# A change to a kernel

A Trainium2 kernel in Tile for eight cores. Each change is traced through the code before it is run; then its result is given, and at the end why.

## The inputs

From the reference program:

~~~python
kernel_name = 'mk_seq_postln_d1_jaxref_r8_d91f28'
~~~

The reference program's inputs, by name, type and shape, before any split over the cores:

~~~text
L0_attn_x: bfloat16 [8, 512, 256]
L0_attn_w_qkv: bfloat16 [256, 768]
L0_attn_w_out: bfloat16 [256, 256]
L0_ffn_gate_w: bfloat16 [16, 256]
L0_ffn_gate_b: bfloat16 [16]
L0_ffn_w1: bfloat16 [16, 176, 256]
L0_ffn_b1: bfloat16 [16, 176]
L0_ffn_w2: bfloat16 [16, 256, 176]
L0_ffn_b2: bfloat16 [16, 256]
L0_ffn_w3: bfloat16 [16, 176, 256]
L0_ffn_b3: bfloat16 [16, 176]
L0_ffn_ws1: bfloat16 [352, 256]
L0_ffn_bs1: bfloat16 [352]
L0_ffn_ws2: bfloat16 [256, 352]
L0_ffn_bs2: bfloat16 [256]
L0_ffn_ws3: bfloat16 [352, 256]
L0_ffn_bs3: bfloat16 [352]
~~~

## The kernel

This version passes the check below.

~~~python
import concourse.bass as bass
import concourse.tile as tile
from concourse import mybir
BF = mybir.dt.bfloat16
F32 = mybir.dt.float32
FH = mybir.dt.float16
AF = mybir.ActivationFunctionType
ALU = mybir.AluOpType
AX = mybir.AxisListType
NT = 25
def input_shard_spec():
    return {"L0_attn_x": (("core_a", "core_b", "hbm"), None, None)}
def kernel(tc, ins, outs):
    nc = tc.nc
    x2 = ins["L0_attn_x"][:, :, :].rearrange("a s d -> (a s) d")
    out = outs[0]
    PE, DVE, ACT, POOL, SP = nc.tensor, nc.vector, nc.scalar, nc.gpsimd, nc.sync
    with tc.sbuf_pool(name="const", bufs=1) as cp, tc.sbuf_pool(name="work", bufs=2) as wk, \
            tc.tile_pool(name="dr", bufs=1, space=bass.MemoryType.DRAM) as dp, \
            tc.psum_pool(name="ps", bufs=1) as ps:
        xT = cp.tile([128, 2, 512], BF, name="xT")
        wq = cp.tile([128, 2, 768], BF, name="wq")
        SP.dma_start_transpose(out=xT[:], in_=x2)
        wqd = ins["L0_attn_w_qkv"][:, :].rearrange("(k p) c -> p k c", p=128)
        ACT.dma_start(out=wq[:, :, 0:512], in_=wqd[:, :, 0:512])
        ACT.dma_start(out=wq[:, :, 512:768], in_=wqd[:, :, 512:768])
        wo = cp.tile([128, 2, 256], BF, name="wo")
        ACT.dma_start(out=wo[:], in_=ins["L0_attn_w_out"][:, :].rearrange("(k p) c -> p k c", p=128))
        bn = cp.tile([128, 128], BF, name="bn")
        b2a = cp.tile([17, 256], BF, name="b2a")
        gb = cp.tile([128, 16], BF, name="gb")
        gwT = cp.tile([128, 2, 16], BF, name="gwT")
        w1T = cp.tile([128, 2, 3168], BF, name="w1T")
        w3T = cp.tile([128, 2, 3168], BF, name="w3T")
        w2T = cp.tile([128, NT, 2, 128], BF, name="w2T")
        w2n = [cp.tile([128, 3200], BF, name=f"w2n{i}") for i in range(2)]
        wz = cp.tile([128, 512], BF, name="wz")
        DVE.memset(wz[:], 0.0)
        wh = cp.tile([128, 240], FH, name="wh")
        DVE.memset(wh[:], 0.0)
        DVE.memset(bn[:], 0.0)
        for dt in range(2):
            DVE.memset(w2n[dt][:, 3168:3200], 0.0)
        SP.dma_start_transpose(out=gwT[:], in_=ins["L0_ffn_gate_w"][:, :])
        SP.dma_start_transpose(out=w1T[:, :, 0:2816], in_=ins["L0_ffn_w1"][:, :, :].rearrange("e h d -> (e h) d"))
        SP.dma_start_transpose(out=w3T[:, :, 0:2816], in_=ins["L0_ffn_w3"][:, :, :].rearrange("e h d -> (e h) d"))
        SP.dma_start_transpose(out=w1T[:, :, 2816:3168], in_=ins["L0_ffn_ws1"][:, :])
        SP.dma_start_transpose(out=w3T[:, :, 2816:3168], in_=ins["L0_ffn_ws3"][:, :])
        for dt in range(2):
            ds = slice(dt * 128, dt * 128 + 128)
            SP.dma_start(out=w2n[dt][:, 2816:3168], in_=ins["L0_ffn_ws2"][ds, :])
            SP.dma_start(out=w2n[dt][:, 0:2816].rearrange("p (e h) -> p e h", e=16),
                         in_=ins["L0_ffn_w2"][:, ds, :].rearrange("e d h -> d e h"))
        for dt in range(2):
            SP.dma_start_transpose(out=w2T[:, :, dt, :], in_=w2n[dt][:])
        pm = cp.tile([128, 2], F32, name="pm")
        pz = cp.tile([128, 4], F32, name="pz")
        POOL.memset(pz[:], 1.0)
        POOL.affine_select(pz[:], pz[:], [[-32, 4]], ALU.is_ge, 0.0, base=0, channel_multiplier=1)
        POOL.affine_select(pz[:], pz[:], [[32, 4]], ALU.is_ge, 0.0, base=15, channel_multiplier=-1)
        POOL.tensor_tensor(pz[:, 0:2], pz[:, 0:2], pz[:, 2:4], op=ALU.add)
        POOL.tensor_tensor(pm[:, 0:1], pz[:, 0:1], pz[:, 1:2], op=ALU.add)
        POOL.tensor_scalar(pm[:, 1:2], pm[:, 0:1], -1.0, 1.0, op0=ALU.mult, op1=ALU.add)
        ident = cp.tile([128, 128], BF, name="ident")
        POOL.memset(ident[:], 1.0)
        POOL.affine_select(ident[:], ident[:], [[1, 128]], ALU.is_equal, 0.0, base=0, channel_multiplier=-1)
        warm = cp.tile([128, 1], F32, name="warm")
        ACT.activation(warm[:], wz[:, 0:1], AF.Exp)
        mhalf = cp.tile([128, 2], F32, name="mhalf")
        POOL.memset(mhalf[:], -0.5)
        for r0, bm, bs in ((0, "L0_ffn_b1", "L0_ffn_bs1"), (32, "L0_ffn_b3", "L0_ffn_bs3")):
            POOL.dma_start(out=bn[r0:r0 + 22, :], in_=ins[bm][:, :].flatten().rearrange("(t p) -> t p", p=128))
            POOL.dma_start(out=bn[r0 + 22:r0 + 24, :], in_=ins[bs][0:256].rearrange("(t p) -> t p", p=128))
            POOL.dma_start(out=bn[r0 + 24:r0 + 25, 0:96], in_=ins[bs][256:352].rearrange("(t p) -> t p", p=96))
        POOL.dma_start(out=gb[:], in_=ins["L0_ffn_gate_b"][:].partition_broadcast(128))
        POOL.dma_start(out=b2a[0:16, :], in_=ins["L0_ffn_b2"][:, :])
        POOL.dma_start(out=b2a[16:17, :], in_=ins["L0_ffn_bs2"][:].rearrange("(o d) -> o d", o=1))
        cmask = cp.tile([128, 128], BF, name="cmask")
        POOL.memset(cmask[:], 0.0)
        POOL.affine_select(cmask[:], cmask[:], [[-1, 128]], ALU.is_ge, -1e30, base=0, channel_multiplier=1)
        idh = cp.tile([128, 128], FH, name="idh")
        idf = cp.tile([128, 128], F32, name="idf")
        id2 = cp.tile([128, 2, 256], BF, name="id2")
        def identities():
            DVE.tensor_scalar(gwT[:], gwT[:], 0.5, None, op0=ALU.mult)
            DVE.memset(id2[:], 0.0)
            DVE.tensor_copy(idh[:], ident[:])
            DVE.tensor_copy(idf[:], ident[:])
            for k in range(2):
                DVE.tensor_copy(id2[:, k, k * 128:k * 128 + 128], ident[:])
        qT = [cp.tile([128, 2, 256], FH, name=f"qT{i}") for i in range(2)]
        kT = [[cp.tile([128, 2, 256], FH, name=f"kT{i}{par}") for i in range(2)] for par in range(2)]
        vaug = cp.tile([128, 4, 16, 17], FH, name="vaug")
        DVE.memset(vaug[:, :, :, 16:17], 1.0)
        chunks = [(0, 2), (2, 1), (3, 1)]
        NC = len(chunks)
        x1T = [cp.tile([128, 2, 128 * k], BF, name=f"x1T{c}") for c, (_, k) in enumerate(chunks)]
        cwT = [cp.tile([17, 128 * k], BF, name=f"cwT{c}") for c, (_, k) in enumerate(chunks)]
        cB = [cp.tile([128, 22, 128 * k], BF, name=f"cB{c}") for c, (_, k) in enumerate(chunks)]
        mine = [cp.tile([128, 256 * k + 2 * (c == 0)], BF, name=f"mine{c}") for c, (_, k) in enumerate(chunks)]
        every = [cp.tile([128, 8, 256 * k + 2 * (c == 0)], BF, name=f"every{c}") for c, (_, k) in enumerate(chunks)]
        bT = cp.tile([128, 64], F32, name="bT")
        ok = cp.tile([128, 4, 16], F32, name="ok")
        ones = cp.tile([128, 1], F32, name="ones")
        POOL.memset(ones[:], 1.0)
        bh = cp.tile([128, 32], F32, name="bh")
        def kk(hf):
            cs = slice(hf * 256, hf * 256 + 256)
            p = ps.tile([128, 2, 256], F32, name="pk", tag="m")
            for mt in range(2):
                for k in range(2):
                    PE.matmul(p[:, mt, :], lhsT=wq[:, k, 256 + mt * 128:256 + mt * 128 + 128], rhs=xT[:, k, cs],
                              start=(k == 0), stop=(k == 1))
            for par in range(2):
                DVE.tensor_scalar(kT[par][hf][:], p[:], pm[:, par:par + 1], None, op0=ALU.mult)
        def qq(hf):
            cs = slice(hf * 256, hf * 256 + 256)
            p = ps.tile([128, 2, 256], F32, name="pq", tag="h", bufs=2)
            for mt in range(2):
                for k in range(2):
                    PE.matmul(p[:, mt, :], lhsT=wq[:, k, mt * 128:mt * 128 + 128], rhs=xT[:, k, cs],
                              start=(k == 0), stop=(k == 1))
            if hf == 0:
                ACT.activation(qT[hf][:], p[:], AF.Copy)
            else:
                DVE.tensor_copy(qT[hf][:], p[:])
        def vv(hf):
            p = ps.tile([128, 2, 256], F32, name="qv", tag="h", bufs=2)
            for s in range(2):
                j = hf * 2 + s
                for k in range(2):
                    PE.matmul(p[:, s, :], lhsT=xT[:, k, j * 128:j * 128 + 128], rhs=wq[:, k, 512:768],
                              start=(k == 0), stop=(k == 1))
            DVE.tensor_copy(vaug[:, hf * 2:hf * 2 + 2, :, 0:16], p[:].rearrange("p s (h d) -> p s h d", d=16))
        def biases():
            bps = ps.tile([128, 64], BF, name="bps", tag="m")
            PE.transpose(bps[:], bn[0:64, :], ident[0:64, 0:64])
            DVE.tensor_copy(bT[:], bps[:])
            DVE.tensor_scalar(bh[:], bps[:, 0:32], 0.5, None, op0=ALU.mult)
        units = []
        for j in range(4):
            nh = (4, 2, 1, 1)[j]
            for a in range(4 // nh):
                for rp in (0, 2):
                    hs = [[8 * mt + 2 * r + par for mt in range(2) for par in range(2)][a * nh:a * nh + nh] for r in (rp, rp + 1)]
                    units.append((j, hs))
        def score(unit, sp):
            j, hs = unit
            w, nh = (j + 1) * 128, len(hs[0])
            st = sp.tile([128, 2, 512], F32, name="st", tag="st", bufs=2)
            for gi in range(nh):
                for i in range(j + 1):
                    for s in range(2):
                        h = hs[s][gi]
                        r = (h % 8) // 2
                        c = gi * w + i * 128
                        PE.matmul(st[:, s, c:c + 128], lhsT=kT[h % 2][i // 2][r * 32:r * 32 + 32, h // 8, (i % 2) * 128:(i % 2) * 128 + 128],
                                  rhs=qT[j // 2][r * 32:r * 32 + 32, h // 8, (j % 2) * 128:(j % 2) * 128 + 128], start=True, stop=True,
                                  tile_position=(r * 32, 0))
            pt = wk.tile([128, 2, 512], FH, name="pt", bufs=4)
            lexp[0] = ACT.activation(pt[:, :, 0:nh * w], st[:, :, 0:nh * w], AF.Exp, scale=0.25)
            dv = pt[:, :, 0:nh * w].rearrange("p s (g w) -> p s g w", g=nh)[:, :, :, j * 128:j * 128 + 128]
            lsel[0] = POOL.affine_select(dv, dv, [[0, 2], [0, nh], [1, 128]], ALU.is_ge, 0.0, base=0, channel_multiplier=-1)
            return pt
        def values(unit, pt, ob, warm, first):
            j, hs = unit
            for i in range(warm):
                PE.matmul(ob[:, 272:512], lhsT=pt[:, 0, 0:128], rhs=wh[:, 0:240], start=(first and i == 0), stop=True, skip_group_check=True)
            o = ob[:, 0:272].rearrange("p (h d) -> p h d", d=17)
            w = (j + 1) * 128
            for s in range(2):
                for gi, h in enumerate(hs[s]):
                    for i in range(j + 1):
                        c = gi * w + i * 128
                        PE.matmul(o[:, h, :], lhsT=pt[:, s, c:c + 128], rhs=vaug[:, i, h, :], start=(i == 0), stop=(i == j))
        def post(j, ob, check=True):
            o = ob[:, 0:272].rearrange("p (h d) -> p h d", d=17)
            if check:
                lo = wk.tile([128, 16], F32, name="lo")
                DVE.tensor_scalar(lo[:], o[:, :, 16], SUM_LO, None, op0=ALU.is_ge)
                DVE.scalar_tensor_tensor(ok[:, j, :], o[:, :, 16], SUM_HI, lo[:], op0=ALU.is_le, op1=ALU.mult)
                if j == 3:
                    okn = wk.tile([128, 1], F32, name="okn")
                    DVE.tensor_reduce(okn[:], ok[:].rearrange("p j h -> p (j h)"), axis=AX.X, op=ALU.add)
                    DVE.tensor_copy(mine[0][:, 512:514], okn[:].to_broadcast([128, 2]))
            rs = wk.tile([128, 16], F32, name="rs")
            DVE.reciprocal(rs[:], o[:, :, 16])
            att = wk.tile([128, 256], FH, name="att")
            DVE.tensor_tensor(att[:].rearrange("p (h d) -> p h d", d=16), o[:, :, 0:16],
                              rs[:].unsqueeze(2).to_broadcast([128, 16, 16]), op=ALU.mult)
            c = max(i for i in range(NC) if chunks[i][0] <= j)
            tt = j - chunks[c][0]
            pt_ = ("m", "h", "m", "m")[j]
            tsl = slice(j * 128, j * 128 + 128)
            csl = slice(tt * 128, tt * 128 + 128)
            ap_ = ps.tile([128, 2, 128], FH, name="ap_", tag=pt_, bufs=1 + (pt_ == "h"))
            for k in range(2):
                PE.transpose(ap_[:, k, :], att[:, k * 128:k * 128 + 128], idh[:])
            attT = wk.tile([128, 2, 128], FH, name="attT")
            DVE.tensor_copy(attT[:], ap_[:])
            r1 = ps.tile([128, 256], F32, name="r1", tag=pt_, bufs=1 + (pt_ == "h"))
            for k in range(2):
                PE.matmul(r1[:], lhsT=xT[:, k, tsl], rhs=id2[:, k, :], start=(k == 0), stop=False)
            for k in range(2):
                PE.matmul(r1[:], lhsT=attT[:, k, :], rhs=wo[:, k, :], start=False, stop=(k == 1))
            st6 = wk.tile([128, 6], F32, name="st6")
            mv = wk.tile([128, 2], F32, name="mv")
            DVE.bn_stats(st6[:], r1[:])
            DVE.bn_aggr(mv[:], st6[:])
            DVE.tensor_scalar(mv[:, 1:2], mv[:, 1:2], 1e-5, None, op0=ALU.add)
            POOL.tensor_tensor(mv[:, 1:2], mv[:, 1:2], mhalf[:, 0:1], op=ALU.pow)
            x1 = wk.tile([128, 256], F32, name="x1")
            DVE.tensor_scalar(x1[:], r1[:], mv[:, 0:1], mv[:, 1:2], op0=ALU.subtract, op1=ALU.mult)
            xp = ps.tile([128, 2, 128], F32, name="xp", tag=pt_, bufs=1 + (pt_ == "h"))
            for k in range(2):
                PE.transpose(xp[:, k, :], x1[:, k * 128:k * 128 + 128], idf[:])
            DVE.tensor_copy(x1T[c][:, :, csl], xp[:])
            xlo = wk.tile([128, 2, 128], BF, name="xlo")
            DVE.tensor_tensor(xlo[:], xp[:], x1T[c][:, :, csl], op=ALU.subtract)
            gs = ps.tile([128, 16], F32, name="gs", tag=pt_, bufs=1 + (pt_ == "h"))
            for k in range(2):
                PE.matmul(gs[:], lhsT=x1T[c][:, k, csl], rhs=gwT[:, k, :], start=(k == 0), stop=False)
            for k in range(2):
                PE.matmul(gs[:], lhsT=xlo[:, k, :], rhs=gwT[:, k, :], start=False, stop=(k == 1))
            gm = wk.tile([128, 1], F32, name="gm")
            DVE.tensor_reduce(gm[:], gs[:], axis=AX.X, op=ALU.max, negate=True)
            pr = wk.tile([128, 16], F32, name="pr")
            sm = wk.tile([128, 1], F32, name="sm")
            th = wk.tile([128, 16], F32, name="th")
            ACT.activation(th[:], gs[:], AF.Tanh, bias=gm[:])
            DVE.tensor_scalar(pr[:], th[:], -1.0, 1.0, op0=ALU.mult, op1=ALU.add)
            DVE.reciprocal(pr[:], pr[:])
            DVE.scalar_tensor_tensor(pr[:], th[:], 1.0, pr[:], op0=ALU.add, op1=ALU.mult, accum_out=sm[:])
            DVE.reciprocal(sm[:], sm[:])
            DVE.tensor_scalar(pr[:], pr[:], sm[:], None, op0=ALU.mult)
            bi = wk.tile([128, 16], F32, name="bi")
            DVE.tensor_tensor(bi[:], pr[:], gb[:], op=ALU.add)
            t8 = wk.tile([128, 8], F32, name="t8")
            DVE.max(out=t8[:], in_=bi[:])
            cw = wk.tile([128, 17], F32, name="cw")
            POOL.memset(cw[:, 16:17], 1.0)
            DVE.scalar_tensor_tensor(cw[:, 0:16], bi[:], t8[:, 5:6], pr[:], op0=ALU.is_ge, op1=ALU.mult)
            cps = ps.tile([17, 128], F32, name="cps", tag=pt_, bufs=1 + (pt_ == "h"))
            PE.transpose(cps[:], cw[:], idf[:])
            DVE.tensor_copy(cwT[c][:, tt * 128:tt * 128 + 128], cps[:])
            if tt == chunks[c][1] - 1:
                spread(c)
        def spread(c):
            W = 128 * chunks[c][1]
            cd = dp.tile([176, W], BF, name=f"cd{c}")
            SP.dma_start(out=cd[:].rearrange("(e m) s -> e m s", m=11),
                         in_=cwT[c][0:16, :].unsqueeze(1).to_broadcast([16, 11, W]))
            for q in range(8):
                SP.dma_start(out=cB[c][q * 16:q * 16 + 16, :, :],
                             in_=cd[:].rearrange("(t q) s -> q t s", q=8)[q].partition_broadcast(16))
        order = [22, 23, 24] + list(range(22))
        ybank = {}
        def up(c, n, h, tanh):
            t = order[n]
            M = 96 if t == 24 else 128
            W = 128 * chunks[c][1]
            for s, wT in ((0, w1T), (1, w3T)):
                for k in range(2):
                    PE.matmul(h[0:M, s, 0:W], lhsT=wT[:, k, t * 128:t * 128 + M], rhs=x1T[c][:, k, :],
                              start=(k == 0), stop=(k == 1))
            g = wk.tile([128, 256], BF, name="g", bufs=14)
            a = wk.tile([128, 256], BF, name="a", bufs=4)
            u = g if t >= 22 else wk.tile([128, 256], BF, name="u", bufs=14)
            if tanh:
                v = wk.tile([128, 256], BF, name="v", bufs=2)
                ACT.activation(a[0:M, 0:W], h[0:M, 0, 0:W], AF.Tanh, bias=bh[0:M, t:t + 1], scale=0.5)
                DVE.tensor_scalar(a[0:M, 0:W], a[0:M, 0:W], 0.5, 0.5, op0=ALU.mult, op1=ALU.add)
                DVE.scalar_tensor_tensor(v[0:M, 0:W], h[0:M, 0, 0:W], bT[0:M, t:t + 1], a[0:M, 0:W], op0=ALU.add, op1=ALU.mult)
                a = v
            else:
                i_act = ACT.activation(a[0:M, 0:W], h[0:M, 0, 0:W], AF.Silu, bias=bT[0:M, t:t + 1])
                if lexp[0] is not None:
                    tc.add_manual_dep(i_act.ins, lexp[0].ins.name, mybir.DependencyInfo(
                        mybir.DependencyClass.NoSync, mybir.DependencyReason.DATA), reason="act table")
                    lexp[0] = None
            DVE.scalar_tensor_tensor(u[0:M, 0:W], h[0:M, 1, 0:W], bT[0:M, 32 + t:33 + t], a[0:M, 0:W], op0=ALU.add, op1=ALU.mult)
            if t < 22:
                (POOL if c > 0 and n % 2 else DVE).tensor_tensor(g[:, 0:W], u[:, 0:W], cB[c][:, t, :], op=ALU.mult)
            return (c, n, t, M, g)
        def down(c, n, t, M, g):
            K = chunks[c][1]
            if n == 0:
                ybank[c] = (ypool[0] if c % 2 == 0 else ps).tile([128, 512], F32, name="y", tag="yo"[c % 2])
            y = ybank[c][:].rearrange("p (t d) -> p t d", t=2)
            if n == 0:
                for tt in range(K):
                    ts = slice(tt * 128, tt * 128 + 128)
                    PE.matmul(y[:, tt, :], lhsT=cwT[c][:, ts], rhs=b2a[:], start=(tt == 0), stop=False, skip_group_check=True)
                    for k in range(2):
                        PE.matmul(y[:, tt, :], lhsT=x1T[c][:, k, ts], rhs=id2[:, k, :], start=False, stop=False,
                                  skip_group_check=True)
            for tt in range(K):
                PE.matmul(y[:, tt, :], lhsT=g[0:M, tt * 128:tt * 128 + 128],
                          rhs=w2T[0:M, t, :, :].rearrange("p a b -> p (a b)"), start=False, stop=(n == NT - 1),
                          skip_group_check=True)
            if n < NT - 1:
                return
            mv = wk.tile([128, 2, 2], F32, name="mvb")
            for tt in range(K):
                st6 = wk.tile([128, 6], F32, name="st6b")
                DVE.bn_stats(st6[:], y[:, tt, :])
                DVE.bn_aggr(mv[:, tt, :], st6[:])
            DVE.tensor_scalar(mv[:, 0:K, 1], mv[:, 0:K, 1], 1e-5, None, op0=ALU.add)
            POOL.tensor_tensor(mv[:, 0:K, 1], mv[:, 0:K, 1], mhalf[:, 0:K], op=ALU.pow)
            for tt in range(K):
                DVE.tensor_scalar(mine[c][:, tt * 256:tt * 256 + 256], y[:, tt, :], mv[:, tt, 0:1], mv[:, tt, 1:2], op0=ALU.subtract, op1=ALU.mult)
        SUM_LO, SUM_HI = 2.0 ** -9, 60000.0
        grp = [list(range(8))]
        def attention_max(j, xp):
            o = ps.tile([128, 512], F32, name="o", tag="o")
            w = (j + 1) * 128
            for h in range(16):
                r, mt = (h % 8) // 2, h // 8
                sn = xp.tile([128, 512], F32, name="sn", tag="sn", bufs=2)
                for i in range(j + 1):
                    PE.matmul(sn[:, i * 128:i * 128 + 128], lhsT=qT[j // 2][r * 32:r * 32 + 32, mt, (j % 2) * 128:(j % 2) * 128 + 128],
                              rhs=kT[h % 2][i // 2][r * 32:r * 32 + 32, mt, (i % 2) * 128:(i % 2) * 128 + 128], start=True, stop=(i < j),
                              tile_position=(r * 32, 0))
                PE.matmul(sn[:, j * 128:w], lhsT=ident[:], rhs=cmask[:], start=False, stop=True)
                nm = wk.tile([128, 1], F32, name="nm")
                DVE.tensor_reduce(nm[:], sn[:, 0:w], axis=AX.X, op=ALU.max, negate=True)
                DVE.tensor_scalar(nm[:], nm[:], 0.25, None, op0=ALU.mult)
                pt = wk.tile([128, 2, 512], FH, name="pt", bufs=4)
                ACT.activation(pt[:, 0, 0:w], sn[:, 0:w], AF.Exp, scale=0.25, bias=nm[:])
                tp = xp.tile([128, 512], FH, name="tp", tag="tp")
                for i in range(j + 1):
                    PE.transpose(tp[:, i * 128:i * 128 + 128], pt[:, 0, i * 128:i * 128 + 128], idh[:])
                DVE.tensor_copy(pt[:, 1, 0:w], tp[:, 0:w])
                for i in range(j + 1):
                    PE.matmul(o[:, h * 17:h * 17 + 17], lhsT=pt[:, 1, i * 128:i * 128 + 128], rhs=vaug[:, i, h, :],
                              start=(i == 0), stop=(i == j))
            return o
        def redo_with_max():
            with tc.psum_pool(name="xp", bufs=1) as xp:
                for j in range(4):
                    post(j, attention_max(j, xp), check=False)
                lexp[0] = None
                ypool[0] = xp
                for c in range(NC):
                    for n in range(NT):
                        down(*up(c, n, ps.tile([128, 2, 256], F32, name="h", tag="h", bufs=2), False))
                    send(c)
        def send(c):
            with tc.collective(replica_groups=grp, shared_outs=[every[c][:]], sems=1) as cc:
                (recv,) = cc.sems
                inc = cc.remote_dma_broadcast_einops(every[c][:], mine[c][:], remote_sem=recv,
                                                     repeat="R p f -> S p R f")
                cc.wait_inc(recv, inc, acquire=[every[c][:]])
            t0, K = chunks[c]
            for tt in range(K):
                for e, r in ((SP, 0), (ACT if c == NC - 1 else SP, 4)):
                    e.dma_start(out=out[r:r + 4, (t0 + tt) * 128:(t0 + tt) * 128 + 128, :].rearrange("r p d -> p r d"),
                                in_=every[c][:, r:r + 4, tt * 256:tt * 256 + 256])
        lsel, lexp, ypool = [None], [None], [None]
        pend, o, gq = [], None, []
        todo = [(c, n) for c in range(NC) for n in range(NT)]
        UP0, TANH, WARM, POSTP = 14, 8, 2, 200
        def flush(warm=0):
            nonlocal o
            unit, pt = pend.pop(0)
            first = o is None
            if first:
                o = ps.tile([128, 512], F32, name="o", tag="o")
            values(unit, pt, o, warm, first)
            if not pend or pend[0][0][0] != unit[0]:
                with tc.high_priority(offset=POSTP):
                    post(unit[0], o)
                o = None
        sp_order = tc.manual_schedule(engines={mybir.EngineType.SP})
        sp_order.__enter__()
        with tc.psum_pool(name="sp", bufs=1) as sp:
            with tc.manual_schedule(engines={mybir.EngineType.PE, mybir.EngineType.DVE}):
                wp = ps.tile([128, 512], F32, name="wp", tag="o")
                for _ in range(7):
                    PE.matmul(wp[:], lhsT=wz[:, 0:128], rhs=wz[:], start=True, stop=True)
                kk(0)
                qq(0)
                vv(0)
                for n in range(2):
                    pend.append((units[n], score(units[n], sp)))
                kk(1)
                qq(1)
                pend.append((units[2], score(units[2], sp)))
                flush(WARM)
                vv(1)
            identities()
            for n, unit in enumerate(units):
                if n < 3:
                    continue
                pend.append((unit, score(unit, sp)))
                if n == 6:
                    biases()
                if len(pend) > 2:
                    flush(WARM if n < UP0 else 0)
                if n >= UP0 and n - UP0 < TANH:
                    c, m = todo.pop(0)
                    gq.append(up(c, m, ps.tile([128, 2, 256], F32, name="h", tag="h", bufs=2), True))
        while pend:
            flush()
        tc.hold_ready_signals(grp, lsel[0].ins)
        with tc.psum_pool(name="hp", bufs=1) as hp:
            i = 0
            ypool[0] = hp
            while todo:
                c, m = todo.pop(0)
                if i % 5 < 3:
                    h = hp.tile([128, 2, 256], F32, name="h2", tag="h2", bufs=3)
                else:
                    h = ps.tile([128, 2, 256], F32, name="h", tag="h", bufs=2)
                gq.append(up(c, m, h, c == 0 and m < TANH))
                i += 1
                for _ in range(2):
                    if len(gq) > 3:
                        q = gq.pop(0)
                        down(*q)
                        if q[1] == NT - 1:
                            send(q[0])
            for q in gq:
                down(*q)
            send(NC - 1)
            nok = wk.tile([128, 1], F32, name="nok")
            DVE.tensor_reduce(nok[:], every[0][:, :, 512], axis=AX.X, op=ALU.add)
            tot = ps.tile([1, 1], F32, name="tot", tag="m")
            PE.matmul(tot[:], lhsT=nok[:], rhs=ones[:], start=True, stop=True)
            toti = cp.tile([1, 1], mybir.dt.int32, name="toti")
            DVE.tensor_copy(toti[:], tot[:])
        good = nc.values_load(toti[0:1, 0:1], min_val=0, max_val=65536)
        with tc.If(good < 65536):
            redo_with_max()
        sp_order.__exit__(None, None, None)
~~~

## The check

Each version is built for the chip and then run in the instruction-level simulator with its race detector on. The run must end, and the outputs must be finite and agree with the reference within bounds. A version can fail by a data race, a semaphore race, a deadlock, NaN or inf, wrong values, a read of memory that it has not written, or a refusal by the build. The simulator fills memory that was never written with NaN and refuses most reads of bytes that still belong to an earlier tile. Tile gives a tile its slot at its first write; tiles of one tag take their slots in the order in which the code first writes them, while other ready work may be reordered; a deadlock over slots is found when the kernel is built. The race detector takes semaphore waits and drains, with what follows from them, as order. Queue order serves between TensorE's matmuls and transposes, except in the row-tile case below; on another engine it does not order a compute instruction's write after an earlier compute instruction's read, whatever the distance. It also counts as data races, when nothing orders them, two engines on one PSUM bank and 32-partition quadrant, reads included; two matmuls from different row tiles of one tiling mode into one bank and quadrant; and two Pool instructions in which different Q7 cores both read or both write the same 16 partitions, the cores being counted from each operand's start partition. A wait on an engine's compute instruction covers its earlier compute instructions. Most reads of SBUF or PSUM bytes last written under another tensor's name are refused, padding included.

## Change 1, to the kernel above

~~~diff
--- before.py
+++ after.py
@@ -133,7 +133,7 @@
                               start=(k == 0), stop=(k == 1))
             DVE.tensor_copy(vaug[:, hf * 2:hf * 2 + 2, :, 0:16], p[:].rearrange("p s (h d) -> p s h d", d=16))
         def biases():
-            bps = ps.tile([128, 64], BF, name="bps", tag="m")
+            bps = ps.tile([128, 64], BF, name="bps", tag="h", bufs=2)
             PE.transpose(bps[:], bn[0:64, :], ident[0:64, 0:64])
             DVE.tensor_copy(bT[:], bps[:])
             DVE.tensor_scalar(bh[:], bps[:, 0:32], 0.5, None, op0=ALU.mult)
@@ -158,7 +158,7 @@
                                   rhs=qT[j // 2][r * 32:r * 32 + 32, h // 8, (j % 2) * 128:(j % 2) * 128 + 128], start=True, stop=True,
                                   tile_position=(r * 32, 0))
             pt = wk.tile([128, 2, 512], FH, name="pt", bufs=4)
-            lexp[0] = ACT.activation(pt[:, :, 0:nh * w], st[:, :, 0:nh * w], AF.Exp, scale=0.25)
+            ACT.activation(pt[:, :, 0:nh * w], st[:, :, 0:nh * w], AF.Exp, scale=0.25)
             dv = pt[:, :, 0:nh * w].rearrange("p s (g w) -> p s g w", g=nh)[:, :, :, j * 128:j * 128 + 128]
             lsel[0] = POOL.affine_select(dv, dv, [[0, 2], [0, nh], [1, 128]], ALU.is_ge, 0.0, base=0, channel_multiplier=-1)
             return pt
@@ -188,6 +188,7 @@
             att = wk.tile([128, 256], FH, name="att")
             DVE.tensor_tensor(att[:].rearrange("p (h d) -> p h d", d=16), o[:, :, 0:16],
                               rs[:].unsqueeze(2).to_broadcast([128, 16, 16]), op=ALU.mult)
+            yield
             c = max(i for i in range(NC) if chunks[i][0] <= j)
             tt = j - chunks[c][0]
             pt_ = ("m", "h", "m", "m")[j]
@@ -198,6 +199,7 @@
                 PE.transpose(ap_[:, k, :], att[:, k * 128:k * 128 + 128], idh[:])
             attT = wk.tile([128, 2, 128], FH, name="attT")
             DVE.tensor_copy(attT[:], ap_[:])
+            yield
             r1 = ps.tile([128, 256], F32, name="r1", tag=pt_, bufs=1 + (pt_ == "h"))
             for k in range(2):
                 PE.matmul(r1[:], lhsT=xT[:, k, tsl], rhs=id2[:, k, :], start=(k == 0), stop=False)
@@ -209,14 +211,18 @@
             DVE.bn_aggr(mv[:], st6[:])
             DVE.tensor_scalar(mv[:, 1:2], mv[:, 1:2], 1e-5, None, op0=ALU.add)
             POOL.tensor_tensor(mv[:, 1:2], mv[:, 1:2], mhalf[:, 0:1], op=ALU.pow)
+            yield
+            yield
             x1 = wk.tile([128, 256], F32, name="x1")
             DVE.tensor_scalar(x1[:], r1[:], mv[:, 0:1], mv[:, 1:2], op0=ALU.subtract, op1=ALU.mult)
+            yield
             xp = ps.tile([128, 2, 128], F32, name="xp", tag=pt_, bufs=1 + (pt_ == "h"))
             for k in range(2):
                 PE.transpose(xp[:, k, :], x1[:, k * 128:k * 128 + 128], idf[:])
             DVE.tensor_copy(x1T[c][:, :, csl], xp[:])
             xlo = wk.tile([128, 2, 128], BF, name="xlo")
             DVE.tensor_tensor(xlo[:], xp[:], x1T[c][:, :, csl], op=ALU.subtract)
+            yield
             gs = ps.tile([128, 16], F32, name="gs", tag=pt_, bufs=1 + (pt_ == "h"))
             for k in range(2):
                 PE.matmul(gs[:], lhsT=x1T[c][:, k, csl], rhs=gwT[:, k, :], start=(k == 0), stop=False)
@@ -228,6 +234,8 @@
             sm = wk.tile([128, 1], F32, name="sm")
             th = wk.tile([128, 16], F32, name="th")
             ACT.activation(th[:], gs[:], AF.Tanh, bias=gm[:])
+            yield
+            yield
             DVE.tensor_scalar(pr[:], th[:], -1.0, 1.0, op0=ALU.mult, op1=ALU.add)
             DVE.reciprocal(pr[:], pr[:])
             DVE.scalar_tensor_tensor(pr[:], th[:], 1.0, pr[:], op0=ALU.add, op1=ALU.mult, accum_out=sm[:])
@@ -240,6 +248,7 @@
             cw = wk.tile([128, 17], F32, name="cw")
             POOL.memset(cw[:, 16:17], 1.0)
             DVE.scalar_tensor_tensor(cw[:, 0:16], bi[:], t8[:, 5:6], pr[:], op0=ALU.is_ge, op1=ALU.mult)
+            yield
             cps = ps.tile([17, 128], F32, name="cps", tag=pt_, bufs=1 + (pt_ == "h"))
             PE.transpose(cps[:], cw[:], idf[:])
             DVE.tensor_copy(cwT[c][:, tt * 128:tt * 128 + 128], cps[:])
@@ -263,24 +272,26 @@
                 for k in range(2):
                     PE.matmul(h[0:M, s, 0:W], lhsT=wT[:, k, t * 128:t * 128 + M], rhs=x1T[c][:, k, :],
                               start=(k == 0), stop=(k == 1))
-            g = wk.tile([128, 256], BF, name="g", bufs=14)
             a = wk.tile([128, 256], BF, name="a", bufs=4)
-            u = g if t >= 22 else wk.tile([128, 256], BF, name="u", bufs=14)
+            if tanh:
+                ACT.activation(a[0:M, 0:W], h[0:M, 0, 0:W], AF.Tanh, bias=bh[0:M, t:t + 1], scale=0.5)
+            else:
+                ACT.activation(a[0:M, 0:W], h[0:M, 0, 0:W], AF.Silu, bias=bT[0:M, t:t + 1])
+            return (c, n, t, M, W, h, a, tanh)
+        def gate(c, n, t, M, W, h, a, tanh):
             if tanh:
                 v = wk.tile([128, 256], BF, name="v", bufs=2)
-                ACT.activation(a[0:M, 0:W], h[0:M, 0, 0:W], AF.Tanh, bias=bh[0:M, t:t + 1], scale=0.5)
                 DVE.tensor_scalar(a[0:M, 0:W], a[0:M, 0:W], 0.5, 0.5, op0=ALU.mult, op1=ALU.add)
                 DVE.scalar_tensor_tensor(v[0:M, 0:W], h[0:M, 0, 0:W], bT[0:M, t:t + 1], a[0:M, 0:W], op0=ALU.add, op1=ALU.mult)
                 a = v
-            else:
-                i_act = ACT.activation(a[0:M, 0:W], h[0:M, 0, 0:W], AF.Silu, bias=bT[0:M, t:t + 1])
-                if lexp[0] is not None:
-                    tc.add_manual_dep(i_act.ins, lexp[0].ins.name, mybir.DependencyInfo(
-                        mybir.DependencyClass.NoSync, mybir.DependencyReason.DATA), reason="act table")
-                    lexp[0] = None
+            u = wk.tile([128, 256], BF, name="u", bufs=26)
             DVE.scalar_tensor_tensor(u[0:M, 0:W], h[0:M, 1, 0:W], bT[0:M, 32 + t:33 + t], a[0:M, 0:W], op0=ALU.add, op1=ALU.mult)
-            if t < 22:
-                (POOL if c > 0 and n % 2 else DVE).tensor_tensor(g[:, 0:W], u[:, 0:W], cB[c][:, t, :], op=ALU.mult)
+            return (c, n, t, M, W, u)
+        def route(c, n, t, M, W, u):
+            if t >= 22:
+                return (c, n, t, M, u)
+            g = wk.tile([128, 256], BF, name="g", bufs=8)
+            (POOL if c > 0 and n % 2 else DVE).tensor_tensor(g[:, 0:W], u[:, 0:W], cB[c][:, t, :], op=ALU.mult)
             return (c, n, t, M, g)
         def down(c, n, t, M, g):
             K = chunks[c][1]
@@ -298,8 +309,9 @@
                 PE.matmul(y[:, tt, :], lhsT=g[0:M, tt * 128:tt * 128 + 128],
                           rhs=w2T[0:M, t, :, :].rearrange("p a b -> p (a b)"), start=False, stop=(n == NT - 1),
                           skip_group_check=True)
-            if n < NT - 1:
-                return
+        def finish(c):
+            K = chunks[c][1]
+            y = ybank[c][:].rearrange("p (t d) -> p t d", t=2)
             mv = wk.tile([128, 2, 2], F32, name="mvb")
             for tt in range(K):
                 st6 = wk.tile([128, 6], F32, name="st6b")
@@ -307,8 +319,11 @@
                 DVE.bn_aggr(mv[:, tt, :], st6[:])
             DVE.tensor_scalar(mv[:, 0:K, 1], mv[:, 0:K, 1], 1e-5, None, op0=ALU.add)
             POOL.tensor_tensor(mv[:, 0:K, 1], mv[:, 0:K, 1], mhalf[:, 0:K], op=ALU.pow)
+            yield
+            yield
             for tt in range(K):
                 DVE.tensor_scalar(mine[c][:, tt * 256:tt * 256 + 256], y[:, tt, :], mv[:, tt, 0:1], mv[:, tt, 1:2], op0=ALU.subtract, op1=ALU.mult)
+            send(c)
         SUM_LO, SUM_HI = 2.0 ** -9, 60000.0
         grp = [list(range(8))]
         def attention_max(j, xp):
@@ -338,13 +353,14 @@
         def redo_with_max():
             with tc.psum_pool(name="xp", bufs=1) as xp:
                 for j in range(4):
-                    post(j, attention_max(j, xp), check=False)
-                lexp[0] = None
+                    for _ in post(j, attention_max(j, xp), check=False):
+                        pass
                 ypool[0] = xp
                 for c in range(NC):
                     for n in range(NT):
-                        down(*up(c, n, ps.tile([128, 2, 256], F32, name="h", tag="h", bufs=2), False))
-                    send(c)
+                        down(*route(*gate(*up(c, n, ps.tile([128, 2, 256], F32, name="h", tag="h", bufs=2), False))))
+                    for _ in finish(c):
+                        pass
         def send(c):
             with tc.collective(replica_groups=grp, shared_outs=[every[c][:]], sems=1) as cc:
                 (recv,) = cc.sems
@@ -356,10 +372,16 @@
                 for e, r in ((SP, 0), (ACT if c == NC - 1 else SP, 4)):
                     e.dma_start(out=out[r:r + 4, (t0 + tt) * 128:(t0 + tt) * 128 + 128, :].rearrange("r p d -> p r d"),
                                 in_=every[c][:, r:r + 4, tt * 256:tt * 256 + 256])
-        lsel, lexp, ypool = [None], [None], [None]
-        pend, o, gq = [], None, []
+        lsel, ypool = [None], [None]
+        pend, o, live = [], None, []
         todo = [(c, n) for c in range(NC) for n in range(NT)]
-        UP0, TANH, WARM, POSTP = 14, 8, 2, 200
+        UP0, WARM, D0 = 14, 3, 12
+        toGate, toRoute, toDown = [], [], []
+        EN = mybir.EngineType
+        def pump():
+            for g in list(live):
+                if next(g, 0) == 0:
+                    live.remove(g)
         def flush(warm=0):
             nonlocal o
             unit, pt = pend.pop(0)
@@ -368,61 +390,69 @@
                 o = ps.tile([128, 512], F32, name="o", tag="o")
             values(unit, pt, o, warm, first)
             if not pend or pend[0][0][0] != unit[0]:
-                with tc.high_priority(offset=POSTP):
-                    post(unit[0], o)
+                live.append(post(unit[0], o))
                 o = None
-        sp_order = tc.manual_schedule(engines={mybir.EngineType.SP})
+        def do_down():
+            q = toDown.pop(0)
+            down(*q)
+            if q[1] == NT - 1:
+                live.append(finish(q[0]))
+        sp_order = tc.manual_schedule(engines={EN.SP, EN.PE, EN.DVE, EN.Activation})
         sp_order.__enter__()
         with tc.psum_pool(name="sp", bufs=1) as sp:
-            with tc.manual_schedule(engines={mybir.EngineType.PE, mybir.EngineType.DVE}):
-                wp = ps.tile([128, 512], F32, name="wp", tag="o")
-                for _ in range(7):
-                    PE.matmul(wp[:], lhsT=wz[:, 0:128], rhs=wz[:], start=True, stop=True)
-                kk(0)
-                qq(0)
-                vv(0)
-                for n in range(2):
-                    pend.append((units[n], score(units[n], sp)))
-                kk(1)
-                qq(1)
-                pend.append((units[2], score(units[2], sp)))
-                flush(WARM)
-                vv(1)
-            identities()
-            for n, unit in enumerate(units):
-                if n < 3:
-                    continue
-                pend.append((unit, score(unit, sp)))
+            wp = ps.tile([128, 512], F32, name="wp", tag="o")
+            for _ in range(7):
+                PE.matmul(wp[:], lhsT=wz[:, 0:128], rhs=wz[:], start=True, stop=True)
+            kk(0)
+            qq(0)
+            vv(0)
+            for n in range(2):
+                pend.append((units[n], score(units[n], sp)))
+            kk(1)
+            qq(1)
+            vv(1)
+            for n in range(2, len(units)):
+                pump()
+                if toGate:
+                    toRoute.append(gate(*toGate.pop(0)))
+                pend.append((units[n], score(units[n], sp)))
+                flush(WARM if n < UP0 else 0)
+                if n == 3:
+                    identities()
                 if n == 6:
                     biases()
-                if len(pend) > 2:
-                    flush(WARM if n < UP0 else 0)
-                if n >= UP0 and n - UP0 < TANH:
+                if n >= UP0:
                     c, m = todo.pop(0)
-                    gq.append(up(c, m, ps.tile([128, 2, 256], F32, name="h", tag="h", bufs=2), True))
+                    toGate.append(up(c, m, ps.tile([128, 2, 256], F32, name="h", tag="h", bufs=2), True))
         while pend:
             flush()
         tc.hold_ready_signals(grp, lsel[0].ins)
         with tc.psum_pool(name="hp", bufs=1) as hp:
-            i = 0
             ypool[0] = hp
-            while todo:
-                c, m = todo.pop(0)
-                if i % 5 < 3:
-                    h = hp.tile([128, 2, 256], F32, name="h2", tag="h2", bufs=3)
+            k = 0
+            while todo or toRoute or toDown or live:
+                pump()
+                while toGate:
+                    toRoute.append(gate(*toGate.pop(0)))
+                if todo:
+                    c, m = todo.pop(0)
+                    if k % 5 < 3:
+                        h = hp.tile([128, 2, 256], F32, name="h2", tag="h2", bufs=3)
+                    else:
+                        h = ps.tile([128, 2, 256], F32, name="h", tag="h", bufs=2)
+                    ctx = up(c, m, h, False)
+                    new = gate(*ctx)
                 else:
-                    h = ps.tile([128, 2, 256], F32, name="h", tag="h", bufs=2)
-                gq.append(up(c, m, h, c == 0 and m < TANH))
-                i += 1
-                for _ in range(2):
-                    if len(gq) > 3:
-                        q = gq.pop(0)
-                        down(*q)
-                        if q[1] == NT - 1:
-                            send(q[0])
-            for q in gq:
-                down(*q)
-            send(NC - 1)
+                    new = None
+                if k >= D0 or not todo:
+                    for _ in range(3):
+                        if toRoute:
+                            toDown.append(route(*toRoute.pop(0)))
+                        if len(toDown) > 2 or not todo and toDown:
+                            do_down()
+                if new:
+                    toRoute.append(new)
+                k += 1
             nok = wk.tile([128, 1], F32, name="nok")
             DVE.tensor_reduce(nok[:], every[0][:, :, 512], axis=AX.X, op=ALU.add)
             tot = ps.tile([1, 1], F32, name="tot", tag="m")
~~~

### Trace

**Step 1, the hunks in order.**
- `biases`: `bps` moves from PSUM tag "m" (one slot) to tag "h" (two slots).
- `score`: `lexp[0]` is no longer recorded.
- `post` becomes a generator with nine `yield`s. Its PSUM tiles keep `pt_ = ("m", "h", "m", "m")[j]`.
- `up` is split into `up`, `gate` and `route`. Tile `u` has 26 slots and `g` has 8. The manual act-table edge goes.
- `down` loses its tail to the generator `finish`, which now calls `send`.
- `redo_with_max` drains the generators one at a time.
- The driver has new lists `live`, `toGate`, `toRoute` and `toDown`, plus `pump`. `flush` appends a `post` instead of running it.
- `sp_order` now fixes SP, PE, DVE and Activation to code order until `sp_order.__exit__`.
- The unit loop and the `hp` loop are rewritten around `pump()`.

**Step 2, `bps` on "h".** It is written by `PE.transpose` at n == 6 and read by two DVE ops directly after. `bps` is BF from BF `bn` and `ident`, as before. At that trip `qq` and `vv` are done with their "h" tiles, and `post(1)` does not exist yet. A free slot is there, and the two readers follow at once in DVE order.

**Step 3, `lexp`.** Is any use left behind? `score`, `up`, `redo_with_max` and the initial list all drop it together. `attention_max` never names it. Activation in code order replaces the ordering edge. No stale name remains.

**Step 4, counting the stages of `post`.** With one `next` per `pump`, the calls do this:
- call 1: `ok`, `rs`, `att`
- call 2: `ap_`, `attT`
- call 3: `r1`, the statistics, the `pow`
- call 4: nothing
- call 5: `x1`, the last reader of `r1`
- call 6: `xp`, `xlo`
- call 7: `gs` up to the Tanh
- call 8: nothing
- call 9: `pr` through `cw`
- call 10: `cps`, the copy to `cwT`, perhaps `spread`

A bare `yield` gives None, and None == 0 is false, so `live.remove(g)` happens only at the end. Of these tiles only `r1` stays open over a `yield`: it is written in call 3 and read in call 5. `gs` is last read by the Tanh in its own call, and `xp` by `xlo` in its own call.

**Step 5, when each `post` starts.** Units per j are 2, 4, 8 and 8, so j=0 has indices 0 and 1, j=1 has 2 to 5, j=2 has 6 to 13, and j=3 has 14 to 21. Two units are pending before the loop, so trip n flushes unit n−2.
- `post(0)` is appended at n=3 and its calls run at n=4 to 13.
- `post(1)` is appended at n=7 and its calls run at n=8 to 17.
- `post(2)` is appended when unit 13 is flushed, at n=15. Its calls 1 to 6 run at n=16 to 21.
- `post(3)` is appended by the second flush in `while pend: flush()`. No `pump` runs between that and the `hp` loop.

**Step 6, `post(0)` and `post(1)` on PSUM.** `post(0)` uses "m" over n=4 to 13, `post(2)` starts at 16, and `kk` is before both. Nothing else asks for "m" while `post(0)` holds `r1` at n=6 to 8, since `bps` has left it.

On "h", `post(1)` holds `r1` at n=10 to 12, before the first `up` at n=14. At n=17 its `cps` wants a slot. The `up` tile of n=16 is still ungated, but that of n=15 was read by `gate` at n=16. One of the two slots is free, and `cps` is read before the next `up`. Is `x1T[0]` complete at the first `up`? `post(1)` call 6 writes its second half at n=13, ahead of n=14.

**Step 7, "m" in the `hp` loop.** Can `post(2)` and `post(3)` need the one "m" slot at the same time? `live` is [post(2), post(3)], pumped in that order:
- k=0: `post(2)` call 7 opens and closes `gs`. `post(3)` call 1 touches no new PSUM tile.
- k=1: `post(2)` call 8 is empty. `post(3)` call 2 opens `ap_` and closes it with `attT`.
- k=2: `post(2)` call 9 uses SBUF only. `post(3)` call 3 writes `r1` into the "m" slot and reads it with `bn_stats`.
- k=3: `post(2)` call 10 runs `cps = ps.tile([17, 128], F32, name="cps", tag=pt_, ...)` with `pt_` "m" and bufs 1, then `PE.transpose(cps[:], cw[:], idf[:])` and `DVE.tensor_copy(cwT[c][:, ...], cps[:])`. `post(3)` call 4 does nothing.
- k=4: `post(3)` call 5 runs `DVE.tensor_scalar(x1[:], r1[:], ...)`.

So `cps` asks for the slot while `r1` still has a reader that the code writes one trip later.

**Step 8, can the order give way?** The transpose into `cps` waits for the release of `r1`, which depends on every accessor of `r1`, the `x1` op among them. That op is on DVE, and DVE is under `manual_schedule(engines={EN.SP, EN.PE, EN.DVE, EN.Activation})`. In code order the copy from `cps` at k=3 stands before `x1` at k=4, so `x1` cannot be issued until the copy is. The copy reads `cps` and therefore needs the transpose.

The cycle is transpose → release of `r1` → `x1` → copy from `cps` → transpose. No other slot can serve: `bufs=1 + (pt_ == "h")` is 1 for "m". First writes of a tag follow code order, so `cps` cannot go ahead of `r1` either. No runtime value enters, so the cycle is there on every schedule.

**Step 9, remaining places, briefly.** `u` holds at most 8 products from the unit loop plus about 12 more before k reaches D0, under 26. `g` is taken in `route` and used by `down` with only two or three waiting, under 8. `y` for c=0 uses "y" in `hp`, and for c=1 uses "o" in `ps`, after `post(3)` has finished with its `o`. `h2` has three slots and is gated in the same trip as `up`. The PSUM total stays at eight banks: m, two h and o, plus four for `sp` or `hp`. No fault was found in these.

**Step 10, weighing.** The other moves hold up as traced. The one failure is the "m" slot at k=3 of the `hp` loop, where `post(2)`'s `cps` and `post(3)`'s open `r1` collide under fixed DVE order. It needs no timing luck and arises while slots are being assigned, so the build should find it before the simulator starts. The forecast is a deadlock.

Verdict before the run: it deadlocks (chance of passing: 4 in 100).

### Result

The version deadlocked.

~~~text
concourse.bass_interp.DeadlockException: Deadlock detected!
Tile cps_1041 (needed by I-1042, InstMatmult from kernel.py::253) is waiting for a slot of tag 'm' of pool 'ps' (bufs=1); all of that tag's slots are held by r1_1021.
If the tiles on a line above must be live at the same time, raise bufs= for their tag or give some of them another tag.
Core 0, ins I-1043, InstTensorCopy from kernel.py::254 deadlocked waiting for instruction I-1042, InstMatmult from kernel.py::253 to complete in instruction I-1043
Core 0, ins I-1045, InstDMACopy from kernel.py::260 deadlocked waiting for instruction I-1043, InstTensorCopy from kernel.py::254 to complete in instruction I-1045
Core 0, ins I-1046, InstDMACopy from kernel.py::263 deadlocked waiting for instruction I-1045, InstDMACopy from kernel.py::260 to complete in instruction I-1046
Core 0, ins I-1047, InstDMACopy from kernel.py::263 deadlocked waiting for instruction I-1045, InstDMACopy from kernel.py::260 to complete in instruction I-1047
Core 0, ins I-1047, InstDMACopy from kernel.py::263 deadlocked waiting for instruction I-1046, InstDMACopy from kernel.py::263 to start in instruction I-1047
Core 0, ins I-1048, InstDMACopy from kernel.py::263 deadlocked waiting for instruction I-1047, InstDMACopy from kernel.py::263 to start in instruction I-1048
Core 0, ins I-1050, InstDMACopy from kernel.py::263 deadlocked waiting for instruction I-1045, InstDMACo
~~~

## Trying a fix

Steps 7 and 8 found this fault: `cps_1041` is `post(2)`'s tile at k=3, `r1_1021` is `post(3)`'s from k=2, and I-1043 is the fixed-order copy ahead of `x1`. The overlapping posts need different tags; "h" has a second slot free whenever `post(3)` asks.

~~~diff
--- before.py
+++ after.py
@@ -192,5 +192,5 @@
             c = max(i for i in range(NC) if chunks[i][0] <= j)
             tt = j - chunks[c][0]
-            pt_ = ("m", "h", "m", "m")[j]
+            pt_ = ("m", "h", "m", "h")[j]
             tsl = slice(j * 128, j * 128 + 128)
             csl = slice(tt * 128, tt * 128 + 128)
~~~

`post(2)` then has "m" alone. On "h", `post(3)` holds `r1` from k=2 to 4; the `up` tile of k=3 takes the other slot and is gated in that trip, and k=4 reads `r1` before its own `up`. The tile left from n=21 is gated at k=0, before `ap_`. PSUM stays at eight banks. The remaining risk is a later fault hidden by the build's stop. Chance of passing: 85 in 100.

The patched version passed the check.

The pass confirms that moving j=3 to "h" removes the cycle, and the check reported no second fault behind it; the patched version was not run on a chip. It cures the fault for the check and keeps every stage of the change. It gives up some room on "h": at k=3 `up` can take only the slot that `post(3)`'s open `r1` leaves. Putting j=2 on "h" instead is another place, untested.

## Why change 1 failed

The rule is Tile's, stated with the check: a tile gets a slot at its first write, tiles of one tag in code order, and "m" has one slot (`bufs=1 + (pt_ == "h")`).

The earlier passing kernel has the same `pt_` line. There `post` had no `yield`, so all of one token block's "m" tiles were written and read in code before the next block's.

On a chip. The build stops while the instructions are being ordered, so no program exists and nothing reaches a chip.

The trace in hindsight. Step 4's sentence that only `r1` stays open over a `yield` holds for the PSUM tiles alone: `att`, `attT` and `x1`, among others in SBUF, are also written before a `yield` and read after it. Steps 7 and 8 decided it, and the recount agrees: nine `yield`s give ten calls, the units are 2, 4, 8 and 8, and `post(2)` makes calls 1 to 6 at n=16 to 21. The message confirms tag, waiter and holder, and that the stop comes at slot assignment. The accesses closed in steps 2, 6 and 9 are still there in the patched version, where "h" also carries `post(3)`, so its pass bears them out.

To carry over. When a routine is cut into `yield` stages and several copies advance together under a fixed engine order, list for each tag, in PSUM or SBUF, which tiles are open across a `yield`. Then check whether another live copy first writes a tile of that tag while open tiles hold all its slots. It deadlocks when every open tile's release has to wait, through engine order or data, for that write.
